# A change to a kernel

A Trainium2 kernel in raw Bass. Each change is traced through the code before it is run; then its result is given, and at the end why.

## The inputs

From the reference program:

~~~python
kernel_name = 'mk_gnn_preln_d2_gnn_r8_d529f2'
~~~

The reference program's inputs, by name, type and shape:

~~~text
x: float32 [6250, 512]
src: int32 [100000]
dst: int32 [100000]
L0_gnn_W: float32 [8, 512, 64]
L0_gnn_att_w: float32 [8, 128]
L1_gnn_norm1_g: float32 [512]
L1_gnn_norm1_b: float32 [512]
L1_gnn_norm2_g: float32 [512]
L1_gnn_norm2_b: float32 [512]
L1_gnn_W_conv: float32 [512, 512]
L1_gnn_b_conv: float32 [512]
L1_gnn_Wq: float32 [512, 512]
L1_gnn_Wk: float32 [512, 512]
L1_gnn_Wv: float32 [512, 512]
L1_gnn_Wo: float32 [512, 512]
L1_gnn_proj: float32 [256, 64]
~~~

## The kernel

This version passes the check below. Parts that the changes do not touch are left out, as marked.

~~~python
from contextlib import ExitStack
import concourse.bass as bass
from concourse import mybir
P = 128
F32 = mybir.dt.float32
BF16 = mybir.dt.bfloat16
I32 = mybir.dt.int32
I16 = mybir.dt.int16
ALU = mybir.AluOpType
ACT = mybir.ActivationFunctionType
AX_X = mybir.AxisListType.X
N = 6250
E = 100000
D = 512
KD = D // P
H, O = 8, 64
TILES = (N + P - 1) // P
LAST = N - (TILES - 1) * P
HO = O + 1
ACC_W = H * HO
# ... lines 21 to 25 left out
COLS = 1024
# ... lines 27 to 30 left out
LOT = 256
# ... lines 32 to 35 left out
AD_W = 14 * D
assert EDGE_ROWS * EDGE_COLS == E and 2 * PAD_COLS >= LOT - 1 and 2 * TILES <= P and P * COLS == 1 << ALL_BITS
SB = COLS // P
LOTS = SB // 2
ROWS = -(-(E + TILES * (LOT - 1)) // COLS)
# ... lines 41 to 53 left out
class Steps:
    def __init__(self, sem, names):
        self.sem, self.names, self.n = sem, list(names), 0
        self.at = {name: i + 1 for i, name in enumerate(self.names)}
        assert len(self.at) == len(self.names)
# ... lines 59 to 62 left out
    def wait(self, engine, name):
        engine.wait_ge(self.sem, self.at[name])
def build(nc, x, src, dst, W0, att_w, norm1_g, norm1_b, norm2_g, norm2_b, W_conv, b_conv, Wq, Wk, Wv, Wo, proj, out):
    with ExitStack() as ctx:
# ... lines 67 to 70 left out
        def sem(name):
            return ctx.enter_context(nc.semaphore(name))
        v, s, g, pet = nc.vector, nc.scalar, nc.gpsimd, nc.tensor
# ... lines 74 to 77 left out
        x1_table = nc.dram_tensor("x1_table", (TILES * P, D), F32).ap()
        ind_table = nc.dram_tensor("ind_table", (TILES, P), BF16).ap()
        bias_table = nc.dram_tensor("bias_table", (6, D), BF16).ap()
        h1_table = nc.dram_tensor("h1_table", (TILES * P, D), F32).ap()
        acc = sb("acc", [P, TILES, ACC_W], F32)
        big = sb("big", [P, BIG_W], F32)
        minorA = sb("minorA", [P, SB, P], I16)
        minorB = sb("minorB", [P, SB, P], I16)
        nodeB = sb("nodeB", [P, SB, P], BF16)
        tables = sb("tables", [P, 2, LOTS, P], I32)
        tileA = tables[0:1, 0, :, :]
        tileB = tables[0:1, 1, :, :]
        onehot = sb("onehot", [P, 2, SB, P], F32)
# ... lines 91 to 99 left out
        one_b = sb("one_b", [P, 1], BF16)
# ... lines 101 to 111 left out
        idx = sb("idx", [P, 4, SB], I32)
# ... lines 113 to 121 left out
        rows_flat = part_of(0, SB * D)
        rows2_flat = part_of(SB * D, SB // 2 * D)
        ad_flat = part_of(SB * D + SB // 2 * D, AD_W)
        keys_flat = part_of(SB * D + SB // 2 * D + AD_W, 2 * COLS)
        wk_flat = part_of(SB * D + SB // 2 * D + AD_W + 2 * COLS, 2 * COLS)
        rows = rows_flat.rearrange("p (a b) -> p a b", b=D)
        rows2 = rows2_flat.rearrange("p (a b) -> p a b", b=D)
        keys = keys_flat.rearrange("p (a c) -> p a c", c=COLS)
        wk = wk_flat.rearrange("p (a c) -> p a c", c=COLS)
        onehotT = (onehotT0[:, :], part_of(2 * CH * ROW_W, COLS // 2).bitcast(BF16))
        ring = part_of(0, 2 * CH * ROW_W).rearrange("p (k b w) -> p k b w", k=2, b=CH)
        keyX, keyY = keys[:, 0, :], keys[:, 1, :]
        wk1, wk2 = wk[:, 0, :], wk[:, 1, :]
        acc_flat = acc[:, :, :].rearrange("p t w -> p (t w)")
        look_flat = look_space[:, :]
        look = look_flat[:, 0:TILES * 3 * H].rearrange("p (t n h) -> p t n h", t=TILES, n=3)
        oh_flat = onehot[:, :, :, :].rearrange("p a b c -> p (a b c)")
        W4 = rows_flat[:, 0:KD * D].rearrange("p (k h o) -> p k h o", k=KD, h=H)
        Wprod = rows_flat[:, KD * D:2 * KD * D].rearrange("p (k h o) -> p k h o", k=KD, h=H)
        attb = oh_flat[:, 0:H * 2 * O].rearrange("p (h a o) -> p h a o", h=H, a=2)
        hbuf = ad_flat[:, 0:2 * D].rearrange("p (a d) -> p a d", a=2)
        hTbuf = ad_flat[:, 2 * D:4 * D].rearrange("p (a d) -> p a d", a=2)
        fbuf = ad_flat[:, 4 * D:4 * D + 2 * ROW_W].rearrange("p (a d) -> p a d", a=2)
        junk = ad_flat[:, 4 * D + 2 * ROW_W:6 * D + 2 * ROW_W].rearrange("p (a d) -> p a d", a=2)
        segment = rows2_flat[:, 0:COLS]
        joined = rows2_flat[:, COLS:2 * COLS]
        break_rows = segment.bitcast(BF16)[:, 0:COLS]
# ... lines 149 to 155 stand in the diff
        psC = pb("psC", [P, COLS], F32)
        psD = pb("psD", [P, 512], F32)
        psE = pb("psE", [P, 512], F32)
# ... lines 159 to 223 left out
        hold = sem("hold")
# ... lines 225 to 265 left out
        rescaled = sem("rescaled")
        weighted = sem("weighted")
        lot_ps = sem("lot_ps")
# ... lines 269 to 275 stand in the diff
        class Batch:
            def __init__(self, i, c):
                self.i, self.c, self.k = i, c, c % 2
            def ahead(self, n):
                return Batch(self.i, self.c + n)
            def __call__(self, per, plus):
                return self.c * per + plus if self.i is None else self.i * (2 * per) + (self.c * per + plus)
            def pair(self, per, plus):
                return self.c // 2 * per + plus if self.i is None else self.i * per + (self.c // 2 * per + plus)
        def batch(n):
            return Batch(None, n)
        def wait_count(engine, signal, value):
            if not isinstance(value, int) or value > 0:
                engine.wait_ge(signal, value)
# ... lines 290 to 319 left out
        def load_masks(sp, b):
            sp.dma_start(breaks[:, b.k, 0:P], mask_table[bass.ds(b(P, 0), P), :]).then_inc(masks_in[b.k], 16)
            sp.dma_start(chunk_marks[0:H, b.k, :, :], chunk_table[:, bass.ds(b(CH, 0), CH)].unsqueeze(0)
                         .broadcast_to([H, 2, CH])).then_inc(masks_in[b.k], 16)
        def layer0_sync(sp):
# ... lines 325 to 349 left out
            sp.wait_ge(lot_added, ADD_CREDIT + ROWS * LOTS)
# ... lines 351 to 353 left out
            sp.dma_start(xlast[0:LAST, :], x[(TILES - 1) * P:N, :]).then_inc(x_last, 16)
            def store_x1(i, q):
                sp.wait_ge(x1_ready, i * 4 + (q + 1))
                sp.dma_start(x1_table[bass.ds(i * (4 * P) + q * P, P), :],
                             acc[:, bass.ds(i * 4 + q, 1), 0:D].rearrange("p a d -> p (a d)")).then_inc(x1_stored, 16)
            with sp.Fori(0, QUADS - 1) as i:
                for q in range(4):
                    store_x1(i, q)
                    sp.dma_start(xin[:, q, :], x[bass.ds(i * (4 * P) + (4 + q) * P, P), :]).then_inc(x_in[q], 16)
# ... lines 363 to 365 left out
            sp.dma_start(x1_table[(TILES - 1) * P:TILES * P, :], acc[:, TILES - 1, 0:D]).then_inc(x1_stored, 16)
            load_attention(sp)
            with sp.Fori(0, QUADS) as i:
                for q in range(4):
                    sp.wait_ge(h1_ready, i * 4 + (q + 1))
                    sp.dma_start(h1_table[bass.ds(i * (4 * P) + q * P, P), :], hout[:, q, :]).then_inc(h1_stored[q], 16)
# ... lines 372 to 388 stand in the diff
                    pool.wait_ge(idx2, b(2, q + 1))
                    if under_sort and q == 1:
                        pool.wait_ge(sortB_done, 1)
                    for a in range(LOTS):
                        pool.wait_ge(lot_ps, b(LB, q * LOTS + a + 1))
                        pool.sem_inc(hold, 1)
                        for u in (2 * a, 2 * a + 1):
                            g.indirect_dma_start(ring[:, b.k, q * SB + u, :], None, feat_table,
                                                 bass.IndirectOffsetOnAxis(ap=idx[:, 2 * b.k + q, u:u + 1], axis=0),
                                                 bounds_check=N - 1, oob_is_err=False).then_inc(rows_arrived[b.k], 16)
# ... lines 399 to 401 left out
            with pool.Fori(1, BATCHES // 2) as i:
# ... lines 403 to 406 left out
            def scale_sums(t):
                row = head_cols[:, bass.ds(t, 1), :, 0:O].rearrange("p a h o -> p (a h) o")
                g.tensor_tensor(row, row, maxd[:, bass.ds(t, 1), :].rearrange("p a h -> p (a h)").unsqueeze(2)
                                .broadcast_to([P, H, O]), ALU.mult).then_inc(x_scaled, 1)
            with pool.Fori(0, TILES) as t:
                scale_sums(t)
            pool.wait_ge(sums_cleared, 2)
            def sum_h1(q):
                g.tensor_tensor(hsum, hsum, hout[:, q, :], ALU.add).then_inc(h_summed, 1)
# ... lines 416 to 420 left out
            with pool.Fori(1, QUADS) as i:
# ... lines 422 to 426 left out
            pool.wait_ge(h_summed, TILES - 1)
            sum_h1(0)
            layer1_gpsimd(pool)
# ... lines 430 to 440 stand in the diff
                s.copy(parts[:, :, q * SB:(q + 1) * SB, :].rearrange("p n b h -> p b n h"),
                       look_ps_of[:, q, :, :, :]).then_inc(parts_kept, 1)
            def keep_onehot(b, q):
                act.wait_ge(turned_ps, b(2, q + 1))
                s.copy(onehot[:, q, :, :].rearrange("p b n -> p (b n)"), onehot_ps).then_inc(onehot_ready, 1)
# ... lines 446 to 451 left out
            def feed(b):
# ... lines 453 to 456 left out
                for q in range(2):
                    put_indices(minorA, b(2, 4 + q), 2 * b.k + q, idx2)
# ... lines 459 to 462 left out
                keep_parts(b.ahead(1), 0)
# ... lines 464 to 466 left out
            for r in range(4):
                put_indices(minorA, r, r, idx2)
            keep_parts(batch(0), 0)
            feed(batch(0))
            with act.Fori(0, BATCHES // 2) as i:
# ... lines 472 to 476 left out
            def make_h1(target, t):
                return s.activation(target, acc[:, bass.ds(t, 1), 0:D].rearrange("p a d -> p (a d)"), ACT.Relu,
                                    scale=stat[:, 3, bass.ds(t, 1)], bias=stat[:, 1, bass.ds(t, 1)])
# ... lines 480 to 483 left out
            with act.Fori(1, QUADS) as i:
                for q in range(4):
# ... lines 486 to 488 left out
                    act.sem_inc(hold, 1)
                    make_h1(hout[:, q, :], i * 4 + q).then_inc(h1_ready, 1)
            act.wait_ge(h_summed, TILES - 4)
            act.wait_ge(squared, TILES - 4)
# ... lines 493 to 499 stand in the diff
                wait_count(dve, turned_ps, b(2, q - 1))
                v.tensor_scalar(onehotT[q], nodes_all[:, q, :], iota_col[:, 0:1], None,
                                ALU.is_equal).then_inc(onehotT_ready, 1)
            def make_onehot(node_t, r, q, signal):
                v.tensor_tensor(onehot[:, q, :, :], iota_row[:, :].unsqueeze(1).broadcast_to([P, SB, P]),
                                node_t[:, :, bass.ds(r, 1)].broadcast_to([P, SB, P]), ALU.is_equal).then_inc(signal, 1)
            def scan_runs(b, start):
                forward, backward = start
                ins = v.tensor_tensor_scan(runs[:, 0, :], breaks[:, b.k, 0:P], logit, forward, ALU.add, ALU.max)
                then = v.tensor_tensor_scan(runs[:, 1, :], breaks[:, b.k, 1:P + 1][:, ::-1], logit[:, ::-1], backward,
                                            ALU.add, ALU.max)
# ... lines 511 to 521 left out
            def carry_runs(b):
# ... lines 523 to 526 left out
                v.tensor_tensor(first_in[0:H, :], ends_ps[b.k][0:H, CH:2 * CH], continues, ALU.add).then_inc(carry_step, 1)
# ... lines 528 to 531 left out
                v.tensor_tensor_scan(carries[0:H, 1, 0:CH - 1][:, ::-1], passes[:, 1:CH][:, ::-1],
                                     first_in[0:H, 1:CH][:, ::-1], -BIG, ALU.add, ALU.max).then_inc(carry_step, 1)
                dve.wait_ge(carry_step, b(CARRY_STEPS, 3))
                v.tensor_tensor(carries[0:H, 0, :], continues, now[:, 0:CH], ALU.add).then_inc(carry_step, 1)
            def find_tops(b):
# ... lines 537 to 541 left out
                v.tensor_reduce(carry, picked, AX_X, ALU.add).then_inc(top_step, 1)
# ... lines 543 to 557 left out
            def rescale(b, tile):
                dve.wait_ge(lot_added, b(LB, ADD_CREDIT))
                row = head_cols[:, bass.ds(tile, 1), :, :].rearrange("p a h w -> p (a h) w")
                v.scalar_tensor_tensor(row, scale_ps[b.k].unsqueeze(2).broadcast_to([P, H, HO]), 1.0, row,
                                       ALU.add, ALU.mult).then_inc(rescaled, 1)
# ... lines 563 to 570 left out
            def add_lot(b, a, tile):
                d = acc[:, bass.ds(tile, 1), :].rearrange("p a (u w) -> p (a u) w", u=2)
                dve.wait_ge(lot_added, b(LB, a + ADD_CREDIT))
# ... lines 574 to 576 left out
                v.tensor_tensor(d, d, (psA, psB)[a % 2][:, :].rearrange("p (u w) -> p u w", u=2)[:, :, 0:HALF_W],
                                ALU.add).then_inc(lot_added, 1)
# ... lines 579 to 607 left out
            dve.sem_inc(lot_added, ADD_CREDIT)
# ... lines 609 to 619 left out
            dve.wait_ge(lot_added, ADD_CREDIT + ROWS * LOTS)
# ... lines 621 to 623 left out
            def make_x1(t, xt):
# ... lines 625 to 627 left out
                v.scalar_tensor_tensor(row, sums, 0.0, xt.rearrange("p (h o) -> p h o", h=H), ALU.max,
                                       ALU.add).then_inc(x1_ready, 1)
            def row_moments(t):
                dve.wait_ge(x1_ready, t + 1)
                dve.sem_inc(hold, 1)
                v.bn_stats(bnst[:, bass.ds(t, 1), :].rearrange("p a c -> p (a c)"),
                           acc[:, bass.ds(t, 1), 0:D].rearrange("p a d -> p (a d)")).then_inc(normed, 1)
# ... lines 635 to 654 left out
            v.scalar_tensor_tensor(var1, dif1, 0.25, var1, ALU.mult, ALU.add).then_inc(moments, 1)
# ... lines 656 to 662 left out
            def sum_square(q):
                v.tensor_tensor(hsqsum, hsqsum, hsq[:, q, :], ALU.add).then_inc(sq_summed, 1)
# ... lines 665 to 687 left out
        def layer0_tensor(pe):
# ... lines 689 to 728 left out
            def lot(b, a):
                q, psum = a // LOTS, (psA, psB)[a % 2]
# ... lines 731 to 733 left out
                pe.wait_ge(lot_added, b(LB, a + ADD_CREDIT - 1))
# ... lines 735 to 761 left out
            pe.sem_inc(lot_ps, RING_CREDIT)
# ... lines 763 to 821 left out
        SPE = Steps(sem("att_pe"), ["hT", "projT", "qT", "kT", "v0", "v1", "diag"] + [f"uk{h}" for h in hs] +
                    ["kmT", "kmB", "uq0", "uq1", "kv0"] +
                    [n for h in hs for n in [f"qfT{h}"] + ([f"uq{h + 2}"] if h < H - 2 else []) +
                     ([f"kv{h + 1}"] if h < H - 1 else []) + [f"at{h}"]] + ["aT", "wo", "last"])
        SACT = Steps(sem("att_act"), ["hT", "projT", "qT", "kT", "sq"] + [f"uk{h}" for h in hs] + [f"ek{h}" for h in hs] +
                     ["eq0", "eq1"] + [n for h in hs for n in [f"qfT{h}"] + ([f"eq{h + 2}"] if h < H - 2 else [])] +
                     ["aT", "wo"])
# ... lines 829 to 837 left out
        shrow = ad_flat[0:1, 4 * D:5 * D]
        bcrow = ad_flat[0:1, 5 * D:6 * D]
        parts1 = rows2_flat[0:1, 512:512 + 3 * D].bitcast(BF16).rearrange("p (n d) -> p n d", n=6)
        bias_rows = keys_flat[0:6, 2 * D:2 * D + D // 2].bitcast(BF16)
        indT = wk1[0:TILES, 0:P // 2].bitcast(BF16)
        ind_rows = ad_flat[0:6, AD_W - TILES * P // 2:].bitcast(BF16)
        bn1_sd = sem("bn1_sd")
        bn1_step = sem("bn1_step")
        SHIFT_ROW = 8
        bn1_shift = sem("bn1_shift")
        bn1_ps = sem("bn1_ps")
# ... lines 849 to 857 stand in the diff
        rowsf = rows_flat
        h_in = rowsf[:, 0:2 * D].rearrange("p (q d) -> p q d", q=2)
        aggn = rowsf[:, 2 * D:4 * D].rearrange("p (q d) -> p q d", q=2)
# ... lines 861 to 883 left out
        x1_in = [sem(f"x1_in{n}") for n in range(4)]
# ... lines 885 to 890 left out
        x1buf = rows2[:, :, :]
# ... lines 892 to 897 left out
        def wait_h1_stored(engine):
            for q in range(4):
                engine.wait_ge(h1_stored[q], 16 * (QUADS + (q == 0)))
        def load_attention(sp):
            for w, place in ((Wq, Wq_s), (Wk, Wk_s), (Wv, Wv_s)):
                sp.dma_start(place, w_by_block(w)).then_inc(Wqkv_loaded, 16)
            for u in range(2):
                sp.dma_start(proj_s[:, :, u, :], proj.rearrange("(t p) d -> p t d", p=P)).then_inc(proj_loaded, 16)
            for vector, place in ((norm1_g, g1c), (norm1_b, b1c)):
                sp.dma_start(place, vector.rearrange("(k p) -> p k", p=P), allow_slow_non_contiguous=True).then_inc(vec_loaded, 16)
        def layer1_sync(sp):
# ... lines 909 to 913 left out
            SPE.wait(sp, "kT")
            sp.dma_start(bcrow, row_of(b_conv)).then_inc(bc_loaded, 16)
            sp.wait_ge(parts_ready, 1)
            sp.dma_start(bias_table.rearrange("n d -> (n d)").rearrange("(u c) -> u c", u=1),
                         parts1.rearrange("p n d -> p (n d)")).then_inc(bias_stored, 16)
            sp.wait_ge(bias_stored, 16)
            SPE.wait(sp, "wo")
# ... lines 921 to 931 stand in the diff
            sp.dma_start(ind_rows[0:3, :], row_of(ind_table.rearrange("t n -> (t n)")).broadcast_to([3, TILES * P])
                         ).then_inc(ind_spread, 16)
            with sp.Fori(0, DENSE_PAIRS - 1) as i:
                for q in range(2):
                    sp.wait_ge(y_ready, i * 2 + (q + 1))
                    sp.dma_start(h_in[:, q, :], h1_table[bass.ds(i * (2 * P) + (2 + q) * P, P), :]).then_inc(hc_in[q], 16)
            sp.wait_ge(y_ready, TILES - 2)
            sp.dma_start(h_in[:, 0, :], h1_table[(TILES - 1) * P:TILES * P, :]).then_inc(hc_in[0], 16)
# ... lines 940 to 942 left out
            with sp.Fori(0, QUADS - 1) as i:
                for q in range(4):
                    sp.wait_ge(out_ready, i * 4 + (q + 1))
                    sp.dma_start(out[bass.ds(i * (4 * P) + q * P, P), :], obuf[:, q, :]).then_inc(out_stored[q], 16)
                    sp.dma_start(x1buf[:, q, :], x1_table[bass.ds(i * (4 * P) + (4 + q) * P, P), :]).then_inc(x1_in[q], 16)
            for q in range(4):
# ... lines 949 to 951 left out
                if q == 0:
                    sp.dma_start(x1buf[:, 0, :], x1_table[(TILES - 1) * P:TILES * P, :]).then_inc(x1_in[0], 16)
            sp.wait_ge(out_ready, TILES)
            sp.dma_start(out[(TILES - 1) * P:N, :], obuf[0:LAST, 0, :]).then_inc(out_stored[0], 16)
            for q in range(4):
                sp.wait_ge(out_stored[q], 16 * (QUADS + (q == 0)))
        def layer1_gpsimd(pool):
            pool.wait_ge(h1_ready, TILES)
            pool.wait_ge(x1_stored, 16 * TILES)
            g.memset(acc_flat[:, 0:SCRATCH], 0.0).then_inc(acc_cleared, 1)
            wait_h1_stored(pool)
# ... lines 963 to 969 stand in the diff
            pool.wait_ge(pool_link, 2)
            def add_y(q, n=P):
                g.tensor_tensor(ysum[0:n, :], ysum[0:n, :], ybuf[0:n, q, :], ALU.add).then_inc(y_summed, 1)
                g.tensor_tensor(ysum2[0:n, :], ysum2[0:n, :], ysq[0:n, q, :], ALU.add).then_inc(y_summed, 1)
            with pool.Fori(0, DENSE_PAIRS) as i:
                for q in range(2):
                    pool.wait_ge(y_kept, i * 4 + (2 * q + 2))
                    pool.sem_inc(hold, 1)
                    add_y(q)
                    pool.wait_ge(y_summed, i * 4 + (2 * q + 2))
                    pool.sem_inc(hold, 1)
# ... lines 981 to 983 left out
            def shift_x1(q, loads):
                pool.wait_ge(x1_in[q], loads)
                pool.sem_inc(hold, 1)
                g.tensor_tensor(x1buf[:, q, :], x1buf[:, q, :], shift2, ALU.add).then_inc(shifted, 1)
            with pool.Fori(0, QUADS) as i:
# ... lines 989 to 997 stand in the diff
            done(s.copy(hT.rearrange("p k n -> p (k n)"), psA[:, :]), "hT")
            SPE.wait(act, "projT")
            done(s.copy(projT, psE[:, 0:M]), "projT")
            act.wait_ge(bn1_step, 4)
            s.activation(sd_c, var_c, ACT.Sqrt, bias=small[:, 0:1]).then_inc(bn1_sd, 1)
            SPE.wait(act, "qT")
            done(s.mul(qT.rearrange("p k n -> p (k n)"), psB[:, :], SCALE), "qT")
            SPE.wait(act, "kT")
# ... lines 1006 to 1009 left out
            for h in hs:
                SPE.wait(act, f"uk{h}")
                done(s.copy(uk[:, h, :, :].rearrange("p t m -> p (t m)"), (psA, psB)[h // 2 % 2][:, h % 2 * 512:h % 2 * 512 + 512]), f"uk{h}")
# ... lines 1013 to 1018 left out
            def exp_q(h):
                SDVE.wait(act, f"bq{h}")
                if h >= 2:
                    SPE.wait(act, f"qfT{h - 2}")
                for t in range(NT):
                    ins = s.activation(qf[:, h % 2, t, :], (psA, psB)[h // 2 % 2][:, h % 2 * 512 + t * M:h % 2 * 512 + (t + 1) * M],
# ... lines 1025 to 1028 left out
            for h in hs:
                SPE.wait(act, f"qfT{h}")
                if h >= 2:
                    SPE.wait(act, f"at{h - 2}")
                done(s.copy(qfT[:, h % 2, :, :].rearrange("p t n -> p (t n)"), psC[:, h % 2 * 512:h % 2 * 512 + 512]), f"qfT{h}")
                if h < H - 2:
                    exp_q(h + 2)
            SPE.wait(act, "aT")
# ... lines 1037 to 1045 stand in the diff
                    act.wait_ge(conv_ps, t - 1)
                s.copy(aggT[:, q, :], psC[:, q * 512:(q + 1) * 512]).then_inc(aggT_ready, 1)
            def keep_y(t, q, first=False):
                act.wait_ge(y_ready, t + 1)
                act.sem_inc(hold, 1)
                s.copy(acc[:, bass.ds(t, 1), 0:D].rearrange("p a d -> p (a d)"), ybuf[:, q, :]).then_inc(y_kept, 1)
                if not first:
# ... lines 1053 to 1059 left out
            with act.Fori(1, DENSE_PAIRS) as i:
# ... lines 1061 to 1066 left out
        def layer1_vector(dve, link, links, make_onehot):
# ... lines 1068 to 1095 left out
            for t, ps in enumerate((psD, psE)):
                SPE.wait(dve, f"v{t}")
                done(v.tensor_copy(values[:, t, :, 0:DH], ps[:, :].rearrange("p (h d) -> p h d", h=H)), f"v{t}")
            SPE.wait(dve, "diag")
# ... lines 1100 to 1119 left out
            SPE.wait(dve, "kmT")
# ... lines 1121 to 1123 left out
            SPE.wait(dve, "kmB")
# ... lines 1125 to 1127 left out
            def max_q(h):
                SPE.wait(dve, f"uq{h}")
# ... lines 1130 to 1137 left out
            def keep_kv(h):
                SPE.wait(dve, f"kv{h}")
                if h >= 2:
                    SPE.wait(dve, f"at{h - 2}")
# ... lines 1142 to 1147 left out
            for h in hs:
                SACT.wait(dve, f"eq{h}")
                done(v.tensor_scalar(qf[:, h % 2, :, :], qf[:, h % 2, :, :], M ** -0.5, KEPS, ALU.mult, ALU.add), f"qf{h}")
# ... lines 1151 to 1156 left out
                SPE.wait(dve, f"at{h}")
                av = psE[:, h % 2 * 256:h % 2 * 256 + NT * (DH + 1)].rearrange("p (t d) -> p t d", t=NT)
                z = zden[:, 2 * (h % 2):2 * (h % 2) + 2]
                done(v.tensor_scalar(z, av[:, :, DH], KEPS, None, ALU.add), f"zd{h}")
# ... lines 1161 to 1165 left out
            for t in range(NT):
                if t == 0:
                    SPE.wait(dve, "last")
                    SACT.wait(dve, "wo")
                done(v.tensor_tensor(hattn[:, t, :], hattn[:, t, :], psD[:, :], ALU.subtract), f"hat{t}")
            step(v.memset(acc_flat[:, SCRATCH:], 0.0))
# ... lines 1172 to 1189 stand in the diff
            link(v.reciprocal(rdeg, rdeg))
            dve.wait_ge(bias_stored, 32)
            dve.wait_ge(ind_ps, 1)
            v.memset(ind_rows, 1.0).then_inc(ind_ready, 1)
            v.tensor_copy(indT, psD[0:TILES, 0:P]).then_inc(ind_ready, 1)
            def average(t, q, first=False):
                if not first:
                    dve.wait_ge(aggT_ps, t - 1)
                v.tensor_scalar(aggn[:, q, :], acc[:, bass.ds(t, 1), 0:D].rearrange("p a d -> p (a d)"),
                                rdeg[:, bass.ds(t, 1)], None, ALU.mult).then_inc(aggn_ready, 1)
            def make_y(t, q, loads, first=False):
                dve.wait_ge(conv_ps, t + 1)
                dve.wait_ge(hc_in[q], loads)
                if not first:
                    dve.wait_ge(y_kept, t * 2 - 2)
                    dve.wait_ge(y_summed, t * 2 - 2)
                return v.scalar_tensor_tensor(ybuf[:, q, :], psA[:, q * 512:(q + 1) * 512], 0.0, h_in[:, q, :],
                                              ALU.max, ALU.add)
            average(0, 0, True)
            average(1, 1, True)
            for t in range(NT):
                average(t + 2, t)
                link(make_y(t, t, 16, True))
                v.tensor_tensor(ybuf[:, t, :], ybuf[:, t, :], hattn[:, t, :], ALU.add).then_inc(y_ready, 1)
            with dve.Fori(1, DENSE_PAIRS - 1) as i:
# ... lines 1215 to 1225 left out
            def step2(ins, signal=bn2_step):
                n2[0] += 1
                ins.then_inc(signal, 1)
                dve.wait_ge(signal, n2[0])
            step2(v.tensor_scalar(mean2, psA[:, 0:D], 1.0 / N, None, ALU.mult))
            step2(v.tensor_tensor(shift2, mean2, mean2, ALU.mult))
            step2(v.tensor_scalar(scale2, psA[:, D:2 * D], 1.0 / N, None, ALU.mult))
# ... lines 1233 to 1238 left out
            def finish(t, q, stores):
                dve.sem_inc(hold, 1)
                v.tensor_tensor(tbuf[:, q, :], acc[:, bass.ds(t, 1), 0:D].rearrange("p a d -> p (a d)"), scale2,
# ... lines 1242 to 1244 left out
                if stores is not None:
                    dve.wait_ge(out_stored[q], stores)
                v.tensor_tensor(obuf[:, q, :], tbuf[:, q, :], x1buf[:, q, :], ALU.add).then_inc(out_ready, 1)
            for q in range(4):
                finish(q, q, None)
            with dve.Fori(1, QUADS) as i:
                for q in range(4):
                    finish(i * 4 + q, q, i * 16)
# ... lines 1253 to 1259 stand in the diff
                    ins = pet.transpose(psA[:, k * MAXN + t * P:k * MAXN + (t + 1) * P], hA[:, t, k * P:(k + 1) * P], ident)
            done(ins, "hT")
            pe.wait_ge(proj_loaded, 32)
# ... lines 1263 to 1267 left out
            for w, ps, name in ((Wq_s, psB, "qT"), (Wk_s, psC, "kT")):
# ... lines 1269 to 1353 left out
            for k in range(KD):
                for t in range(NT):
                    ins = pet.transpose(psA[:, k * MAXN + t * P:k * MAXN + (t + 1) * P], attn[:, t, k * P:(k + 1) * P], ident)
            done(ins, "aT")
            SACT.wait(pe, "aT")
            pe.wait_ge(Wo_loaded, 16)
            for t in range(NT):
                for k in range(KD):
                    ins = pet.matmul(psB[:, t * 512:(t + 1) * 512], hT[:, k, t * P:(t + 1) * P], Wo_s[:, k, :],
                                     start=(k == 0), stop=(k == KD - 1))
# ... lines 1364 to 1384 stand in the diff
                pe.wait_ge(aggn_ready, t + 1)
                if not first:
                    pe.wait_ge(aggT_ready, t - 1)
                for k in range(KD):
                    ins = pet.transpose(psC[:, q * 512 + k * P:q * 512 + (k + 1) * P], aggn[:, q, k * P:(k + 1) * P], ident)
                ins.then_inc(aggT_ps, 1)
            def convolve(t, q, first=False):
                pe.wait_ge(aggT_ready, t + 1)
                if not first:
                    pe.wait_ge(y_ready, t - 1)
                for k in range(KD):
                    pet.matmul(psA[:, q * 512:(q + 1) * 512], aggT[:, q, k * P:(k + 1) * P], Wc_s[:, k, :],
                               start=(k == 0), stop=False)
                if first:
                    pe.wait_ge(ind_spread, 32)
                    pe.wait_ge(bias_stored, 32)
                pet.matmul(psA[:, q * 512:(q + 1) * 512],
                           ind_rows.rearrange("p (t n) -> p t n", n=P)[:, bass.ds(t, 1), :].rearrange("p a n -> p (a n)"),
                           bias_rows, start=False, stop=True).then_inc(conv_ps, 1)
            turn(0, 0, True)
            turn(1, 1, True)
            convolve(0, 0, True)
            turn(2, 0)
            convolve(1, 1, True)
            with pe.Fori(1, DENSE_PAIRS) as i:
# ... lines 1410 to 1419 left out
        def _(sp):
            def load_keys(order, signal):
                for edge_end, place in zip(order, (wk1, wk2)):
                    sp.dma_start(place[0:EDGE_ROWS, 0:EDGE_COLS].bitcast(I32),
                                 edge_end.rearrange("(p c) -> p c", c=EDGE_COLS)).then_inc(signal, 16)
# ... lines 1425 to 1435 left out
            sp.dma_start(acc[0:LAST, TILES - 1, 0:D], x[(TILES - 1) * P:N, :]).then_inc(x_loaded, 16)
            with sp.Fori(0, DENSE_PAIRS) as i:
                for q in range(2):
                    sp.wait_ge(feat_ready, i * 2 + (q + 1))
                    sp.dma_start(feat_table[bass.ds(i * (2 * P) + q * P, P), :], fbuf[:, q, :]).then_inc(feat_stored[q], 16)
# ... lines 1441 to 1480 left out
        def _(act):
            links = [0]
            def link(ins):
                links[0] += 1
                ins.then_inc(act_link, 1)
                act.wait_ge(act_link, links[0])
            act.wait_ge(consts, N_CONST)
            act.wait_ge(x_loaded, 16 * 5)
            def statistics(function, column):
                for t in range(TILES):
                    if t >= 2:
                        act.wait_ge(act_link, links[0] - 1)
# ... lines 1493 to 1495 left out
                act.wait_ge(act_link, links[0])
            statistics(ACT.Identity, 0)
            link(s.mul(stat[:, 1, :], stat[:, 0, :], -1.0 / D))
            for t in range(TILES):
                if t >= 2:
                    act.wait_ge(act_link, links[0] - 1)
# ... lines 1502 to 1504 left out
            act.wait_ge(act_link, links[0])
            s.activation(stat[:, 3, :], stat[:, 2, :], ACT.Sqrt, scale=1.0 / D, bias=small[:, 0:1]).then_inc(var_ready, 1)
            act.wait_ge(rstd_ready, 1)
            def make_h(t, q):
                s.activation(hbuf[:, q, :], acc[:, bass.ds(t, 1), 0:D].rearrange("p a d -> p (a d)"), ACT.Relu,
                             scale=stat[:, 3, bass.ds(t, 1)], bias=stat[:, 1, bass.ds(t, 1)]).then_inc(h_ready, 1)
# ... lines 1511 to 1515 left out
            def copy_feat(t, q, stores):
                act.wait_ge(feat_ps, t + 1)
                s.copy(alphas[:, bass.ds(t, 1), :], (psD, psE)[q][:, 0:2 * H].rearrange("p (a c) -> p a c", a=1))
                if stores is not None:
                    act.wait_ge(feat_stored[q], stores * 16)
                    act.sem_inc(hold, 1)
                s.copy(fbuf[:, q, ACC_W:ROW_W], (psD, psE)[q][:, H:2 * H])
                s.copy(fbuf[:, q, 0:ACC_W].rearrange("p (h w) -> p h w", w=HO)[:, :, 0:O],
                       psB[:, q * D:(q + 1) * D].rearrange("p (h o) -> p h o", h=H)).then_inc(feat_ready, 1)
# ... lines 1525 to 1532 left out
            with act.Fori(1, DENSE_PAIRS - 1) as i:
                for q in range(2):
                    copy_hT(i * 2 + (q + 1), 1 - q)
                    act.sem_inc(hold, 1)
# ... lines 1537 to 1544 left out
        def _(dve):
            links = [0]
            def link(ins):
                links[0] += 1
                ins.then_inc(dve_link, 1)
                dve.wait_ge(dve_link, links[0])
# ... lines 1551 to 1555 left out
            dve.wait_ge(dve_link, links[0])
# ... lines 1557 to 1574 left out
            def prepare(turn):
# ... lines 1576 to 1583 left out
                for j in range(TILES):
                    if j >= 2:
                        dve.wait_ge(dve_link, links[0] - 1)
# ... lines 1587 to 1590 left out
                dve.wait_ge(dve_link, links[0])
# ... lines 1592 to 1595 left out
                dve.wait_ge(pads_known, turn)
# ... lines 1597 to 1622 left out
            def sort(turns, plan, between=None):
                bufs, at = (keyX, keyY), 1
# ... lines 1625 to 1631 left out
                for m in range(ROW_BITS + 1, ALL_BITS + 1):
# ... lines 1633 to 1637 left out
                    for js in (range(m - ROW_BITS - 1, -1, -1), range(ROW_BITS - 1, -1, -1)):
                        assert plan[n] == (steps[0], at), (plan[n], steps[0], at)
                        n += 1
                        dve.wait_ge(turned, turns + n)
# ... lines 1642 to 1650 left out
            def slot_fields(sorted_keys, other, minor_t, node_t, tile_t, turns, first):
# ... lines 1652 to 1656 left out
                if first:
                    v.scalar_tensor_tensor(segment, other, 1024.0, seg, ALU.mult, ALU.add).then_inc(row_end, 1)
# ... lines 1659 to 1661 left out
                if first:
# ... lines 1663 to 1671 left out
                    v.tensor_tensor(mark_rows[:, 1, :], joined[:, 0:SB], by_chunk[:, :, 0], ALU.add).then_inc(masks_ready, 1)
                else:
                    v.tensor_copy(small[:, 1:2], small[:, 0:1]).then_inc(fields, 1)
                dve.wait_ge(fieldsT, turns)
# ... lines 1676 to 1682 left out
                if first:
                    row0 = count[0:1, :, 0]
                    v.tensor_copy(row0, psB[0:1, 0:P:2]).then_inc(nodes_out, 1)
# ... lines 1686 to 1719 left out
        def _(pe):
# ... lines 1721 to 1727 left out
            def count_pads(turn):
                pe.wait_ge(counted, turn)
# ... lines 1730 to 1767 left out
            def turn_fields(at, turn):
                pe.wait_ge(sort_step, (stepsA, stepsB)[turn - 1])
# ... lines 1770 to 1773 left out
                pe.wait_ge(fields, turn)
# ... lines 1775 to 1806 left out
~~~

## The check

Each version is built for the chip and then run in the instruction-level simulator with its race detector on. The run must end, and the outputs must be finite and agree with the reference within bounds. A version can fail by a data race, a semaphore race, a deadlock, NaN or inf, wrong values, a read of memory that it has not written, or a refusal by the build. The simulator fills memory that was never written with NaN and refuses most reads of bytes that still belong to an earlier tile. The race detector takes semaphore waits and drains, with what follows from them, as order. Queue order serves between TensorE's matmuls and transposes, except in the row-tile case below; on another engine it does not order a compute instruction's write after an earlier compute instruction's read, whatever the distance. It also counts as data races, when nothing orders them, two engines on one PSUM bank and 32-partition quadrant, reads included; two matmuls from different row tiles of one tiling mode into one bank and quadrant; and two Pool instructions in which different Q7 cores both read or both write the same 16 partitions, the cores being counted from each operand's start partition. A wait on an engine's compute instruction covers its earlier compute instructions. Most reads of SBUF or PSUM bytes last written under another tensor's name are refused, padding included.

## Change 1, to the kernel above

~~~diff
--- before.py
+++ after.py
@@ -149,7 +149,7 @@
         mark_rows = joined[:, P:P + SB].bitcast(BF16).rearrange("p (n b) -> p n b", n=2)
         def row_bufs(*places):
             pairs = [place[:, 2 * D * n:2 * D * (n + 1)] for place, count in places for n in range(count)]
-            assert len(pairs) == 2 * LOTS
+            assert len(pairs) % LOTS == 0
             return pairs
         psA = pb("psA", [P, COLS], F32)
         psB = pb("psB", [P, COLS], F32)
@@ -269,7 +269,7 @@
         onehot_b = onehot[:, :, :, :].rearrange("p q b n -> p (q b n)").bitcast(BF16)[:, 1::2].rearrange(
             "p (q b n) -> p q b n", q=2, b=SB)
         lot_added = sem("lot_added")
-        LOT_CREDIT, ADD_CREDIT = 2 * LOTS, 2
+        LOT1_CREDIT, ADD_CREDIT = 3 * LOTS, 2
         RING_CREDIT = 2 * LB
         RUN_STEPS, CARRY_STEPS, TOP_STEPS = 4, 5, 8
         head_cols = acc_flat.rearrange("p (t h w) -> p t h w", t=TILES, w=HO)
@@ -372,17 +372,6 @@
             sp.wait_ge(h1_ready, TILES)
             sp.dma_start(h1_table[(TILES - 1) * P:TILES * P, :], hout[:, 0, :]).then_inc(h1_stored[0], 16)
             layer1_sync(sp)
-        def gather_rows(pool, table, bufs, idx_sem, lot_sem, arrived):
-            with pool.Fori(0, ROWS // 2) as i:
-                for q in range(2):
-                    pool.wait_ge(idx_sem, i * 2 + (q + 1))
-                    for hf in range(2):
-                        pool.wait_ge(lot_sem, i * 8 + (4 * q + 2 * hf + 2 + LOT_CREDIT - 2 * LOTS))
-                        pool.sem_inc(hold, 1)
-                        for b in range(4 * hf, 4 * hf + 4):
-                            g.indirect_dma_start(bufs[4 * q + b // 2][:, b % 2 * D:(b % 2 + 1) * D], None, table,
-                                                 bass.IndirectOffsetOnAxis(ap=idx[:, q, b:b + 1], axis=0),
-                                                 bounds_check=N - 1, oob_is_err=False).then_inc(arrived[q][hf], 16)
         def layer0_gpsimd(pool):
             def gather_batch(b, under_sort=False):
                 for q in range(2):
@@ -430,11 +419,6 @@
         def layer0_scalar(act, link, links):
             def put_indices(minor_t, r, q, signal):
                 s.copy(idx[:, q, :], minor_t[:, :, bass.ds(r, 1)].rearrange("p b a -> p (b a)")).then_inc(signal, 1)
-            def next_indices(minor_t, i, q, arrived, signal):
-                for u in range(2):
-                    act.wait_ge(arrived[q][u], i * 64 + 64)
-                act.sem_inc(hold, 1)
-                put_indices(minor_t, i * 2 + (q + 2), q, signal)
             def keep_parts(b, q):
                 act.wait_ge(look_ps, b(2, q + 1))
                 wait_count(act, logit_done, b(1, 0))
@@ -493,7 +477,7 @@
             act.wait_ge(h1_stored[0], 16 * QUADS)
             act.sem_inc(hold, 1)
             make_h1(hout[:, 0, :], TILES - 1).then_inc(h1_ready, 1)
-            layer1_scalar(act, link, links, put_indices, next_indices)
+            layer1_scalar(act, link, links, put_indices)
         def layer0_vector(dve, link, links):
             def make_onehotT(b, q):
                 dve.wait_ge(row_loaded[q], b(16, 16))
@@ -849,9 +833,31 @@
         parts_ready = sem("parts_ready")
         bias_stored = sem("bias_stored")
         acc_cleared = sem("acc_cleared")
-        rows_l1 = row_bufs((rows_flat, 4), (ad_flat[:, 6 * D:], 4))
+        rows_l1 = row_bufs((rows_flat, 4), (ad_flat[:, 6 * D:], 4), (rows2_flat, 2), (wk_flat, 2))
+        RING1 = len(rows_l1) // LOTS
+        CYCLE = 2 * RING1
+        assert RING1 == 3
+        class Row:
+            def __init__(self, i, c):
+                self.i, self.c, self.q, self.place = i, c, c % 2, c % RING1
+            def __call__(self, per, plus):
+                return self.c * per + plus if self.i is None else self.i * (CYCLE * per) + (self.c * per + plus)
+            def turn(self, per, plus):
+                n = self.c // RING1
+                return n * per + plus if self.i is None else self.i * (2 * per) + (n * per + plus)
+            def ahead(self, n):
+                return Row(self.i, self.c + n)
+        def each_row(engine, first, do):
+            turns = ROWS // CYCLE
+            for c in range(first, CYCLE if first else 0):
+                do(Row(None, c))
+            with engine.Fori(1 if first else 0, turns) as i:
+                for c in range(CYCLE):
+                    do(Row(i, c))
+            for c in range(turns * CYCLE, ROWS):
+                do(Row(None, c))
         idx3 = sem("idx3")
-        h_arrived = [[sem(f"h_arrived{q}{u}") for u in range(2)] for q in range(2)]
+        h_arrived = [[sem(f"h_arrived{q}{u}") for u in range(2)] for q in range(3)]
         onehot1_ready = sem("onehot1_ready")
         lot1_ps = sem("lot1_ps")
         lot1_added = sem("lot1_added")
@@ -921,11 +927,11 @@
             sp.dma_start(bias_rows, bias_table).then_inc(bias_stored, 16)
             for vector, place in ((norm2_g, g2row), (norm2_b, b2row)):
                 sp.dma_start(place, row_of(vector).broadcast_to([P, D])).then_inc(g2_loaded, 16)
-            for q in range(4):
-                sp.dma_start(x1buf[:, q, :], x1_table[q * P:(q + 1) * P, :]).then_inc(x1_in[q], 16)
             sp.wait_ge(lot1_added, ADD_CREDIT + ROWS * LOTS)
             for q in range(2):
                 sp.dma_start(h_in[:, q, :], h1_table[q * P:(q + 1) * P, :]).then_inc(hc_in[q], 16)
+            for q in range(4):
+                sp.dma_start(x1buf[:, q, :], x1_table[q * P:(q + 1) * P, :]).then_inc(x1_in[q], 16)
             sp.wait_ge(ind_ready, 2)
             sp.dma_start(ind_table, indT).then_inc(ind_spread, 16)
             sp.wait_ge(ind_spread, 16)
@@ -963,7 +969,24 @@
             pool.wait_ge(colsum_ps, 1)
             SPE.wait(pool, "kT")
             pool.sem_inc(hold, 1)
-            gather_rows(pool, h1_table, rows_l1, idx3, lot1_ps, h_arrived)
+            def gather_row(r):
+                pool.wait_ge(idx3, r(1, 1))
+                if r.i is None and r.c == RING1 - 1:
+                    SPE.wait(pool, "aT")
+                for hf in range(2):
+                    pool.wait_ge(lot1_ps, r(LOTS, 2 * hf + 2))
+                    pool.sem_inc(hold, 1)
+                    for b in range(4 * hf, 4 * hf + 4):
+                        g.indirect_dma_start(rows_l1[LOTS * r.place + b // 2][:, b % 2 * D:(b % 2 + 1) * D], None, h1_table,
+                                             bass.IndirectOffsetOnAxis(ap=idx[:, r.place, b:b + 1], axis=0),
+                                             bounds_check=N - 1, oob_is_err=False).then_inc(h_arrived[r.place][hf], 16)
+            for c in range(CYCLE):
+                gather_row(Row(None, c))
+            with pool.Fori(1, ROWS // CYCLE) as i:
+                for c in range(CYCLE):
+                    gather_row(Row(i, c))
+            for c in range(ROWS // CYCLE * CYCLE, ROWS):
+                gather_row(Row(None, c))
             pool.wait_ge(lot1_added, ADD_CREDIT + ROWS * LOTS)
             g.memset(ysum, 0.0).then_inc(pool_link, 1)
             g.memset(ysum2, 0.0).then_inc(pool_link, 1)
@@ -989,9 +1012,9 @@
                 for q in range(4):
                     shift_x1(q, i * 16 + 16)
             shift_x1(0, 16 * (QUADS + 1))
-        def layer1_scalar(act, link, links, put_indices, next_indices):
-            put_indices(minorB, 0, 0, idx3)
-            put_indices(minorB, 1, 1, idx3)
+        def layer1_scalar(act, link, links, put_indices):
+            for c in range(RING1):
+                put_indices(minorB, c, c, idx3)
             done = SACT.done
             SPE.wait(act, "hT")
             act.wait_ge(x1_stored, 16 * TILES)
@@ -1037,9 +1060,12 @@
             done(s.copy(hT.rearrange("p k n -> p (k n)"), psA[:, :]), "aT")
             SPE.wait(act, "wo")
             done(s.copy(hattn.rearrange("p t d -> p (t d)"), psB[:, :]), "wo")
-            with act.Fori(0, ROWS // 2) as i:
-                for q in range(2):
-                    next_indices(minorB, i, q, h_arrived, idx3)
+            def next_indices(r):
+                for u in range(2):
+                    act.wait_ge(h_arrived[r.place][u], r.turn(64, 64))
+                act.sem_inc(hold, 1)
+                put_indices(minorB, r(1, RING1), r.place, idx3)
+            each_row(act, 0, next_indices)
             def turn_out(t, q, first=False):
                 act.wait_ge(aggT_ps, t + 1)
                 if not first:
@@ -1172,18 +1198,18 @@
             dve.wait_ge(acc_cleared, 1)
             dve.sem_inc(lot1_added, ADD_CREDIT)
             make_onehot(nodeB, 0, 0, onehot1_ready)
-            with dve.Fori(0, ROWS // 2) as i:
-                for q in range(2):
-                    tiles = [dve.value_load(tileB[0:1, a, bass.ds(i * 2 + q, 1)], min_val=0, max_val=TILES - 1)
-                             for a in range(LOTS)]
-                    for a in range(LOTS):
-                        if a == 1:
-                            dve.wait_ge(lot1_ps, i * 8 + (4 * q + LOT_CREDIT))
-                            make_onehot(nodeB, i * 2 + (q + 1), 1 - q, onehot1_ready)
-                        dve.wait_ge(lot1_added, i * 8 + (4 * q + a + ADD_CREDIT))
-                        dve.wait_ge(lot1_ps, i * 8 + (4 * q + a + 1 + LOT_CREDIT))
-                        d = acc[:, bass.ds(tiles[a], 1), 0:D + 1].rearrange("p a d -> p (a d)")
-                        v.tensor_tensor(d, d, (psA, psB)[a % 2][:, 0:D + 1], ALU.add).then_inc(lot1_added, 1)
+            def add_row(r):
+                tiles = [dve.value_load(tileB[0:1, a, bass.ds(r(1, 0), 1)], min_val=0, max_val=TILES - 1)
+                         for a in range(LOTS)]
+                for a in range(LOTS):
+                    if a == 1:
+                        dve.wait_ge(lot1_ps, r(LOTS, LOT1_CREDIT))
+                        make_onehot(nodeB, r(1, 1), 1 - r.q, onehot1_ready)
+                    dve.wait_ge(lot1_added, r(LOTS, a + ADD_CREDIT))
+                    dve.wait_ge(lot1_ps, r(LOTS, a + 1 + LOT1_CREDIT))
+                    d = acc[:, bass.ds(tiles[a], 1), 0:D + 1].rearrange("p a d -> p (a d)")
+                    v.tensor_tensor(d, d, (psA, psB)[a % 2][:, 0:D + 1], ALU.add).then_inc(lot1_added, 1)
+            each_row(dve, 0, add_row)
             dve.wait_ge(lot1_added, ADD_CREDIT + ROWS * LOTS)
             v.tensor_scalar(indc, acc[:, :, D], 1.0, None, ALU.min).then_inc(deg_ready, 1)
             link(v.tensor_scalar(rdeg, acc[:, :, D], 1.0, None, ALU.max))
@@ -1253,7 +1279,7 @@
             finish(TILES - 1, 0, 16 * QUADS)
         def layer1_tensor(pe):
             done = SPE.done
-            pe.sem_inc(lot1_ps, LOT_CREDIT)
+            pe.sem_inc(lot1_ps, LOT1_CREDIT)
             pe.wait_ge(hA_ready, NT)
             for k in range(KD):
                 for t in range(NT):
@@ -1364,21 +1390,22 @@
             done(ins, "wo")
             SACT.wait(pe, "wo")
             done(pet.matmul(psD[:, :], select_last, hattn[:, NT - 1, :], start=True, stop=True), "last")
-            with pe.Fori(0, ROWS // 2) as i:
-                for q in range(2):
-                    pe.wait_ge(onehot1_ready, i * 2 + (q + 1))
-                    for a in range(LOTS):
-                        psum = (psA, psB)[a % 2]
-                        if a % 2 == 0:
-                            pe.wait_ge(h_arrived[q][a // 2], i * 64 + 64)
-                        pe.wait_ge(lot1_added, i * 8 + (4 * q + a + ADD_CREDIT - 1))
-                        for b in (2 * a, 2 * a + 1):
-                            pet.matmul(psum[:, 0:D], onehot[:, q, b, :], rows_l1[4 * q + a][:, b % 2 * D:(b % 2 + 1) * D],
-                                       start=(b % 2 == 0), stop=(b % 2 == 1))
-                        for b in (2 * a, 2 * a + 1):
-                            ins = pet.matmul(psum[:, D:D + 1], onehot_b[:, q, b, :], one_b[:, :],
-                                             start=(b % 2 == 0), stop=(b % 2 == 1))
-                        ins.then_inc(lot1_ps, 1)
+            def sum_row(r):
+                pe.wait_ge(onehot1_ready, r(1, 1))
+                for a in range(LOTS):
+                    psum = (psA, psB)[a % 2]
+                    if a % 2 == 0:
+                        pe.wait_ge(h_arrived[r.place][a // 2], r.turn(64, 64))
+                    pe.wait_ge(lot1_added, r(LOTS, a + ADD_CREDIT - 1))
+                    for b in (2 * a, 2 * a + 1):
+                        pet.matmul(psum[:, 0:D], onehot[:, r.q, b, :],
+                                   rows_l1[LOTS * r.place + a][:, b % 2 * D:(b % 2 + 1) * D],
+                                   start=(b % 2 == 0), stop=(b % 2 == 1))
+                    for b in (2 * a, 2 * a + 1):
+                        ins = pet.matmul(psum[:, D:D + 1], onehot_b[:, r.q, b, :], one_b[:, :],
+                                         start=(b % 2 == 0), stop=(b % 2 == 1))
+                    ins.then_inc(lot1_ps, 1)
+            each_row(pe, 0, sum_row)
             pe.wait_ge(deg_ready, 1)
             pet.transpose(psD[0:TILES, 0:P], indc, ident).then_inc(ind_ps, 1)
             def turn(t, q, first=False):
~~~

### Trace

1. Hunks in order.
- `row_bufs`: the assert now asks for a multiple of LOTS.
- `LOT_CREDIT` 8 becomes `LOT1_CREDIT` 12 (semaphore lot1_ps).
- `gather_rows` and the old `next_indices` go, and the signature of layer1_scalar changes.
- `rows_l1` gains two pairs of rows2_flat and two of wk_flat. `Row` and `each_row` are new, and h_arrived grows from 4 to 6 semaphores.
- Sync: the x1buf load moves behind the full lot1_added wait.
- Pool: `gather_row` uses idx[:, place], h_arrived[place] and rows_l1, with a wait on "aT" at row 2.
- Scalar: three first puts into idx, then `next_indices` by row.
- Vector: `add_row`. Tensor: credit 12 and `sum_row` over psA/psB.

2. Sizes. COLS = 1024 gives SB = 8, LOTS = 4. TILES = 49. ROWS = ceil((100000 + 49*255)/1024) = ceil(112495/1024) = 110. One pair is 2*D = 1024 words. rows_flat is 4096 words, so 4 pairs. ad_flat[:, 6*D:] is 8*512 = 4096, so 4 pairs. rows2_flat is 4*512 = 2048, so 2 pairs. wk_flat is 2048, so 2 pairs. That is 12 pairs, so RING1 = 3 and the assert holds. No SBUF is added.

3. Loop coverage. CYCLE = 6, and 110//6 = 18 trips cover rows 0..107. The tail does 108 and 109. Pool unrolls 0..5, then `Fori(1, 18)` covers 6..107, then the same tail. For row 107, i = 17 and c = 5: r(1,0) = 17*6+5 = 107. Its turn(64,64) = 17*128+64+64 = 2304 = 36*64, the 36th use of place 2. Row 108 has place 0 and turn 36*64+64 = 2368, the 37th use. Parity q survives because CYCLE is even.

4. Can a gather overwrite rows still being multiplied? `pool.wait_ge(lot1_ps, r(LOTS, 2 * hf + 2))` at row 3, half 0 wants 14, which is credit 12 plus two lots: lots 0 and 1 of row 0, the readers of pairs 0 and 1. Row 2, half 1 wants 12, met by credit alone. Row 109, half 1 wants 440 = 12 + 428, the end of row 106, which has place 1 like 109. The ring is sound against itself.

5. Indices. The first puts raise idx3 to 3. Row 3 waits for 4, produced by next_indices(0) after both halves of h_arrived[0] reach 64. That is also the completion of the gathers that used idx[:, 0, :]. The last read is minorB row 109+3 = 112, inside 128. idx has four slots, so place 2 is legal. Its fill from the sorted fields is in left-out lines; nothing printed limits it below 112.

6. Vector and Tensor. `dve.wait_ge(lot1_ps, r(LOTS, LOT1_CREDIT))` at row 1 wants 16, which is row 0 finished with onehot[:, 0], the slot about to be rewritten. The add of row r, lot a wants 4r+a+13, exactly its own lot. PE before lot a wants lot1_added 4r+a+1, which with credit 2 means lot 4r+a-2 has been added: the last user of that PSUM tensor. onehot1_ready starts at 1 and gains one per row; row 109 wants 110. No deadlock appears: Pool at row 2 waits only for "aT", and PE needs row 0 only after "last", while rows 0 and 1 were already issued.

7. Padding slots. Out-of-bounds indices leave old bytes in the destination, and a one-hot zero times NaN would be NaN. Does place 2 hold never-written words? With ROW_W = ACC_W + 8 = 528 (head width from `fbuf[:, q, ACC_W:ROW_W]`), the layer-0 ring reaches over rows2_flat and most of wk_flat, and onehotT or the sort wrote the rest. The exact contents depend on left-out lines. No non-finite writer is printed.

8. The x1buf load. x1buf is all of rows2. Its first DMA now follows `sp.wait_ge(lot1_added, ADD_CREDIT + ROWS * LOTS)`, so every PE read of place 2 is over. indT in wk1 and the ind_rows memset also come after that wait on Vector. These close.

9. What else lives in rows2_flat or wk_flat when row 2 is gathered? `parts1 = rows2_flat[0:1, 512:512 + 3 * D]` is words 512..2047 of partition 0. Row 2 writes rows_l1[8] (words 0..1023) and rows_l1[9] (1024..2047) on all partitions, so both overlap parts1. Its reader is the DMA `sp.dma_start(bias_table..., parts1...)`, whose end is known only through bias_stored reaching 16.

10. Does Pool inherit that completion? Its printed waits before row 2 are h1_ready, x1_stored, h1_stored, colsum_ps, "kT", idx3, "aT" and the lot1_ps credit. None is bias_stored. idx3 = 3 is raised by Scalar at the very start of layer 1. Does "aT" carry it? "aT" is signalled by PE after the attention transposes. The printed waits on bias_stored are Sync's 16, Vector's 32 after all lots, and PE's 32 in the first convolve, all but Sync's long after "aT".

11. Could Sync pass the order to PE? After `sp.wait_ge(bias_stored, 16)` Sync itself does `SPE.wait(sp, "wo")`, later than "aT", and only then issues more DMAs. The Wo load that PE waits on comes after PE's "aT" signal anyway. Vector may have written parts1 before feeding the heads, which would order the write of parts1, not the DMA's read. The Trainium skill's DMA page says only the completion semaphore at its full count gives the order and that nothing orders DMAs across engines. So a DMA read of partition 0 and a gather's write of it are unordered on the printed lines.

12. Did the earlier layout have this? rows_l1 stopped at rows_flat and ad_flat[6*D:], and the x1buf load over rows2 was issued by Sync itself, after its bias_stored wait. The hazard comes with the new place 2. A hidden wait for bias_stored in the left-out Vector or PE attention lines would close it; none is printed.

13. Other tenants of rows2_flat and wk_flat in attention (operands such as hT or attn) are placed in left-out lines. PE's "wo" matmuls still read hT after "aT"; whether hT lies there cannot be told.

14. Weighing. Counts, ring, tail and credits agree. The one uncovered pair is Sync's DMA reading parts1 against Pool's row 2 gather writing the same words of rows2_flat, separated by "aT", which does not include bias_stored. In time the DMA probably finishes first, so values would stay right, but the detector goes by order. The forecast is a data race, with some doubt left by the hidden attention lines.

Verdict before the run: it fails with a data race (chance of passing: 39 in 100).

### Result

The version failed with a data race.

~~~text
RaceCondition: Single-core race (core 0)
WRITE(big) without proper synchronization with prior op READ(big) that updates bias_stored to 16, but this WRITE only waited on bias_stored >= 0. Both are SDMA packets (numbered per (queue, engine) ring, over the whole run, in the order their producers registered them): prior is packets on HWDGE queue of SP (qSPDynamicHW) engines 0 (#452 on engine 0); current is packets on SWDGE queue 0 (qPoolDynamic) engines 0,1,2,3,4,5,6,7,8,9,10,11,12,13,14,15 (#897 on engine 0): different DMA queues, and nothing but a waited semaphore orders packets across queues. Remedy: wait the earlier DMA's semaphore b [cut]
Prior Instruction I-404 :  SP DMACopy wait:S[parts_ready]>=1 out=[dt.bfloat16@bias_table_set:[[3072, 1], [1, 3072]]] in=[dt.bfloat16@big_set+9216:[[34816, 1], [1, 3072]]] queue=qSPDynamicHW mode=Copy oob_is_err=True cce_op=AluOpType.bypass single_packet=False ant_dge_precooked=True  update:S[bias_stored]+=16
Current Instruction I-1093 :  PL DMACopy out=[dt.float32@big_set+4608:[[17408, 128], [1, 512]]] in=[dt.float32@h1_table_set:[[512, 6272], [1, 512]], dt.int32@idx_set+17:[[32, 128], [1, 1]], R[Pool_val_6249_1091]] queue=qPoolDynamic mode=Copy oob_is_err=False cce_op=AluOpType.bypass single_packet=False ant_dge_precooked=False  update:S[h_arrived20]+=16
~~~

## Trying a fix

Steps 9 to 11 found it. I-404 reads `parts1` at bf16 offset 9216, word 4608; I-1093, place 2 (`h_arrived20`, `idx_set+17`), writes from word 4608 with `bias_stored` at 0. Pool must wait for 16 beside "aT", before row 2 alone.

~~~diff
--- before.py
+++ after.py
@@ -974,4 +974,5 @@
                 if r.i is None and r.c == RING1 - 1:
                     SPE.wait(pool, "aT")
+                    pool.wait_ge(bias_stored, 16)
                 for hf in range(2):
                     pool.wait_ge(lot1_ps, r(LOTS, 2 * hf + 2))
~~~

The wait for 16 covers the whole read of `parts1`, and every later gather follows it on Pool. The second increment, to 32, is issued after Sync's own wait for 16, so it cannot race with this wait. The store needs "kT" and `parts_ready`, and nothing printed makes these wait for Pool's row 2, so no deadlock shows. The remaining doubt is another tenant of `rows2_flat` or `wk_flat` in left-out lines, likely the larger risk. Chance of passing: 77 in 100.

The patched version passed the check.

The run confirms that the full-count wait cures the race, and that no other tenant of `rows2_flat` or `wk_flat`, a doubt resting on left-out lines, fails the check; the patched version was not run on a chip. "with `bias_stored` at 0" misreads "only waited on bias_stored >= 0", which is Pool's wait, not the value. Row 2's gathers can no longer overlap the store; the three-place ring stays.

## Why change 1 failed

The full completion count of the earlier DMA, once waited for, orders a later one on another queue against it; the message says that nothing but a waited semaphore orders packets across queues, and the Trainium skill's page "DMA: Bandwidth & Descriptors" says that the data has landed only at the full count. Before the change the gather places of layer 1 left `rows2_flat` alone, and Sync waited for `bias_stored` itself before its `x1buf` loads there. A chip has the same gap, so a late store could send gathered h1 bytes into the bias table. That outcome is not run.

The trace in hindsight. The forecast was right, and by the real cause. Step 9 found the overlap and step 10 decided it by listing Pool's waits. Step 11's "The Wo load that PE waits on comes after PE's "aT" signal anyway" rested in part on left-out lines: PE's wait on `Wo_loaded` is printed after that signal, but the load is not printed. Step 14's "the DMA probably finishes first" was a guess, not run. The result settles step 12's doubt: no hidden attention wait covered `bias_stored`. The patched version settles steps 7 and 13 for the simulator: old bytes in place 2 and other tenants of `rows2_flat` and `wk_flat` caused no failure, and the `minorB` rows up to 112 in step 5 were readable.

To carry over. When a gather ring is extended over scratch memory, list every DMA that still reads or writes that scratch and, except where one ring already puts its reads before the gather's writes, check that the gathering engine, directly or through what it waits on, has that DMA's full completion count; a compute milestone such as "aT" need not carry it.
